# A change to a kernel

A Trainium2 kernel in raw Bass. Each change is traced through the code before it is run; then its result is given, and at the end why.

## The inputs

The reference program's inputs, by name, type and shape:

~~~text
x: float32 [8, 256, 256]
ctx_1024: float32 [8, 77, 256]
L0_attn_W_qkv: float32 [256, 768]
L0_attn_W_proj: float32 [256, 256]
L0_attn_b_proj: float32 [256]
L0_xattn_wq: float32 [256, 256]
L0_xattn_bq: float32 [256]
L0_xattn_wk: float32 [256, 256]
L0_xattn_bk: float32 [256]
L0_xattn_wv: float32 [256, 256]
L0_xattn_bv: float32 [256]
L0_xattn_wo: float32 [256, 256]
L0_xattn_bo: float32 [256]
L0_ffn_Wg: float32 [8, 256]
L0_ffn_W1: float32 [8, 682, 256]
L0_ffn_W2: float32 [8, 682, 256]
L0_ffn_W3: float32 [8, 256, 682]
L1_attn_ln_gamma: float32 [256]
L1_attn_ln_beta: float32 [256]
L1_attn_Wq: float32 [256, 1024]
L1_attn_Wk: float32 [256, 1024]
L1_attn_Wv: float32 [256, 1024]
L1_attn_Wo: float32 [1024, 256]
L1_xattn_Wv: float32 [16, 16]
L1_xattn_Wk: float32 [16, 16]
L1_xattn_Wq: float32 [16, 16]
L1_xattn_Wo: float32 [256, 256]
L1_xattn_bo: float32 [256]
L1_ffn_Wr: float32 [8, 256]
L1_ffn_W1: float32 [8, 1024, 256]
L1_ffn_b1: float32 [8, 1024]
L1_ffn_W2: float32 [8, 256, 1024]
L1_ffn_b2: float32 [8, 256]
~~~

## The kernel

This version passes the check below. Parts that the changes do not touch are left out, as marked.

~~~python
import math
from contextlib import ExitStack
import concourse.bass as bass
from concourse import mybir
P = 128
ALU = mybir.AluOpType
ACT = mybir.ActivationFunctionType
AX = mybir.AxisListType
F32 = mybir.dt.float32
BF16 = mybir.dt.bfloat16
I32 = mybir.dt.int32
U32 = mybir.dt.uint32
B, S, D = 8, 256, 256
SC = 77
HEADS = 16
QT_N = S // P
DT = D // P
# ... lines 18 to 21 left out
EXPERTS = 8
TOP = 2
REGION = TILES
SPARES = QT_N * TOP + 1
TABLE_BLOCKS = EXPERTS * REGION + SPARES
TOKENS = B * S
TOKEN, GATE, FIRST_EXPERT, ROW = D, D + 1, D + 3, D + 4
def count(per_block, n, j):
    return (n + 1) * per_block + j + 1
def idle_products(eng, out, ident, n):
    for _ in range(n):
        eng.matmul(out[:, 0:P], ident[:, :], ident[:, :], start=True, stop=True)
def attention_crossed(nc, name, env, q_scale, wq, wk, wv, wo, bq, bk, bv, bo, w_landed, route, experts):
    X, ident, neg_half, eps = env["X"], env["ident"], env["neg_half"], env["eps"]
    half_mask, one_row, half_ones = env["half_mask"], env["one_row"], env["half_ones"]
    ctx_in, ct = env["ctx_in"], env["ct"]
    turn_ctx = route["turn_ctx"]
    DH, GROUPS, CHUNKS, HALVES = 16, 4, 2, 2
    BANKS = 7
    PITCH = 144
    units = B * CHUNKS
    K_GROUPS = [(0, 3), (3, 6), (6, 8)]
    START = [[], [(-2, "r1")]]
# ... lines 45 to 47 left out
    FIRST = [("c", g) for g in range(3) if turn_ctx] + [("b", 0)] * (bv is not None) + [("k", 0, 0), ("k", 1, 0), ("v", 0), ("x", 0), ("q", 0)]
# ... lines 49 to 81 left out
    with ExitStack() as stack:
        def sb(n, shape, dt=F32):
            return stack.enter_context(nc.sbuf_tensor(f"{name}_{n}", shape, dt))
        used = []
        def sem(n):
            used.append(nc.alloc_semaphore(f"{name}_{n}"))
            return used[-1]
# ... lines 89 to 96 left out
        bv_wide = sb("bv_wide", [P, DT, P]) if bv is not None else None
# ... lines 98 to 132 left out
        experts["place_banks"](ring, expert_banks)
# ... lines 134 to 166 left out
        def expert_bank_free(eng, which, c=0):
            i = expert_banks["h"][c] if which == "h" else expert_banks[which]
            wait_left(eng, last_turn[i])
        def rows(r):
            return slice(2 * DH * r, 2 * DH * (r + 1))
        def batches_of(t):
            b0, b1 = K_GROUPS[t[-1]]
            return b0, b1, b1 - b0
        def even_odd(v):
            return v.rearrange("p (a two) (half d) -> p a (two half) d", two=2, half=2)[:, :, 0::3, :]
        with nc.Block() as block:
            @block.sync
            def _(eng):
                for b in range(B):
                    eng.wait_ge(added, b + 1)
                    tiles = slice(b * QT_N, (b + 1) * QT_N)
                    eng.dma_start(route["sums"].rearrange("(t p) d -> p t d", p=P)[:, tiles, :], X[:, tiles, :]).then_inc(route["kept"], 16)
                    if b == FULL_BY[0]:
                        experts["first_loads"](eng)
                    for i, last in enumerate(FULL_BY):
                        if b == last + 1:
                            for par in range(2):
                                eng.wait_ge(scattered[par], ((last - par) // 2 + 1) * 64)
                            experts["load_early"](eng, i)
                for sc in scattered:
                    eng.wait_ge(sc, B // 2 * 64)
                experts["sync"](eng)
            @block.vector
            def _(eng):
# ... lines 196 to 256 left out
                def choose(b):
# ... lines 258 to 269 left out
                    for k in range(TOP):
                        ins = eng.tensor_tensor(chosen[:, k, :, :], route["experts"][:, :].unsqueeze(1).to_broadcast([P, QT_N, EXPERTS]),
# ... lines 272 to 275 left out
                    eng.tensor_copy(xr[:, par, :, TOKEN], route["from_end"][:, b * QT_N:(b + 1) * QT_N])
                def slots(b):
                    par, taken = b % 2, route["taken"]
# ... lines 279 to 292 left out
                for w in range(HALVES):
                    for c in range(CHUNKS):
                        if bk is None:
                            eng.memset(k_bias[:, c, w:w + 1], 0.0).then_inc(built, 1)
                            eng.tensor_copy(k_top[:, c, w:w + 1], one_row[:, w:w + 1]).then_inc(built, 1)
                        else:
                            eng.tensor_tensor(k_bias[:, c, w:w + 1], bk[:, c:c + 1], half_mask[:, w:w + 1], ALU.mult).then_inc(built, 1)
# ... lines 300 to 302 left out
                if bv is not None:
                    eng.tensor_copy(bv_wide[:, :, :], bv[:, :].unsqueeze(2).to_broadcast([P, DT, P])).then_inc(built, 1)
# ... lines 305 to 308 left out
                if bv is not None:
                    eng.wait_ge(made, events.index(("b", 0)) + 1)
                    eng.tensor_tensor(bo[:, :], bo[:, :], bank("b", 0)[:, 0:D], ALU.add).then_inc(bias_out, 1)
                eng.wait_ge(cleared, 4)
                maximum(0)
                for u in range(units):
# ... lines 315 to 320 left out
                    if c == 0:
                        if b + 2 < B:
                            norm(b + 2)
                        if b >= 3:
                            slots(b - 3)
                            for i, last in enumerate(FULL_BY):
                                if b - 3 == last:
                                    experts["snapshot"](eng, last)
# ... lines 329 to 338 left out
                x = experts["vector_parts"](eng)
# ... lines 340 to 343 left out
                for c in range(1, experts["chunks"]):
# ... lines 345 to 355 left out
                for c in range(2, experts["chunks"]):
# ... lines 357 to 360 left out
                route["list_blocks"](eng)
                x["token_and_gate"](1)
                x["out"](1, EARLY[1][0])
                for n in range(2, len(EARLY)):
                    for c in range(experts["chunks"]):
# ... lines 366 to 372 left out
            @block.scalar
            def _(eng):
# ... lines 375 to 391 left out
                def take(t):
                    if t[0] in "bo":
# ... lines 394 to 400 left out
                    if t[0] == "r2" and t[1] < B - 2:
                        eng.wait_ge(apart_done, t[1] + 1)
                        eng.activation(odds[:, :], apart[:, :], ACT.Exp).then_inc(odds_done, 1)
# ... lines 404 to 415 left out
                    elif t[0] == "q":
                        b = t[1]
                        raw = q_raw[b % 2]
                        if bq is None:
                            ins = eng.activation(raw[:, :, :], halves, ACT.Copy, scale=float(q_scale))
                        else:
                            for c in range(CHUNKS):
                                ins = eng.activation(raw[:, c, :], halves[:, c, :], ACT.Identity, bias=bq[:, c:c + 1], scale=float(q_scale))
# ... lines 424 to 445 left out
                def exponential(u, r):
# ... lines 447 to 449 left out
                    eng.activation(prob[u % 2][0:SC, r, :], bank("p", u, r)[0:SC, :], ACT.Exp).then_inc(exp_done, 1)
                for s, v in w_landed:
# ... lines 452 to 475 left out
                x = experts["scalar_parts"](eng)
# ... lines 477 to 480 left out
                for c in range(1, experts["chunks"]):
# ... lines 482 to 491 left out
                for c in range(2, experts["chunks"]):
# ... lines 493 to 495 left out
                for n in range(2, len(EARLY)):
                    for c in range(experts["chunks"]):
# ... lines 498 to 501 left out
            @block.gpsimd
            def _(eng):
# ... lines 504 to 518 left out
                def bias(b):
                    xb = X[:, b * QT_N:(b + 1) * QT_N, :]
                    eng.wait_ge(xn_done, b + 1)
                    eng.tensor_tensor(xb, xb, bo[:, :].unsqueeze(1).to_broadcast([P, QT_N, D]), ALU.add).then_inc(biased, 1)
                def odds_of(b):
                    eng.wait_ge(apart_done, b + 1)
                    eng.wait_ge(slot_done, b)
                    eng.tensor_tensor(odds[:, :], env["e"][:, 0:QT_N], apart[:, :], ALU.pow).then_inc(odds_done, 1)
                def send(b, tiles=range(QT_N)):
                    par = b % 2
                    eng.wait_ge(slot_done, b + 1)
                    if b == 0:
                        for s, v in route["zeroed"]:
                            eng.wait_ge(s, v)
                    for i, last in enumerate(FULL_BY):
                        if b == last + 1 and tiles[0] == 0:
                            eng.wait_ge(*experts["early_landed"][i])
                    for q in tiles:
                        for k in range(TOP):
                            eng.indirect_dma_start(route["table"], bass.IndirectOffsetOnAxis(ap=slot_i[:, par, q, k:k + 1], axis=0),
# ... lines 539 to 545 left out
                for s, v in w_landed:
                    eng.wait_ge(s, v)
                if bv is not None:
# ... lines 549 to 560 left out
                x = experts["pool_parts"](eng)
# ... lines 562 to 573 left out
            @block.tensor
            def _(eng):
                for s, v in w_landed:
                    eng.wait_ge(s, v)
                if turn_ctx:
                    eng.wait_ge(*route["ctx_landed"])
                def make(t):
# ... lines 581 to 588 left out
                    elif t[0] == "b":
                        eng.wait_ge(built, 10)
                        for d in range(DT):
                            ins = eng.matmul(out[:, 0:D], bv_wide[:, d, :], wo[:, d, :], start=(d == 0), stop=(d == DT - 1))
                    elif t[0] == "k":
# ... lines 594 to 596 left out
                        for d in range(DT):
                            ins = eng.matmul(out[:, 0:n * SC], wk[:, d, t[1] * P:(t[1] + 1) * P], ct[:, d, b0:b1, :].rearrange("p b k -> p (b k)"),
                                             start=(d == 0), stop=(d == DT - 1))
                    elif t[0] == "v":
                        if turn_ctx and t[1] == 0:
                            wait_out(eng, "c", 2)
                        for d in range(DT):
                            ins = eng.matmul(out[0:SC, 0:D], ct[:, d, t[1], :], wv[:, d, :], start=(d == 0), stop=(d == DT - 1))
# ... lines 605 to 609 left out
                    elif t[0] == "q":
                        wait_out(eng, "x", t[1])
                        for c in range(CHUNKS):
                            for d in range(DT):
                                ins = eng.matmul(out[:, c * S:(c + 1) * S], wq[:, d, c * P:(c + 1) * P], xt[:, d, :], start=(d == 0), stop=(d == DT - 1))
                    elif t[0] == "o":
                        last = t[1] == B - 1
                        eng.wait_ge(o_out, CHUNKS * (t[1] + 1) - last)
                        for q in range(QT_N):
                            if last:
                                eng.wait_ge(last_out, q + 1)
                            for c in range(CHUNKS):
                                ins = eng.matmul(out[:, q * D:(q + 1) * D], o_t[:, c, q * P:(q + 1) * P], wo[:, c, :], start=(c == 0), stop=(c == 1))
# ... lines 623 to 629 left out
                    elif t[0] == "r1":
                        wait_out(eng, "r0", t[1])
                        for q in range(QT_N):
                            for d in range(DT):
                                ins = eng.matmul(out[:, q * EXPERTS:(q + 1) * EXPERTS], xr_t[:, d, q * P:(q + 1) * P], route["wr"][:, d, :],
                                                 start=(d == 0), stop=(d == DT - 1))
                    else:
                        eng.wait_ge(both_done, t[1] + 1)
                        w = QT_N * EXPERTS
                        for a, m in enumerate((route["before"], route["ones"])):
# ... lines 640 to 709 left out
                x = experts["tensor_parts"](eng)
                chunks = experts["chunks"]
# ... lines 712 to 734 left out
                make(("r2", B - 1))
                x["down"](1)
                for n in range(2, len(EARLY)):
                    for c in range(chunks):
                        x["up"](n, c)
                    if n + 1 < len(EARLY):
                        x["turn"](n + 1)
                    x["down"](n)
                x["rest"]()
        nc.clear_and_free_semaphores(used + experts["sems"])
        nc.all_engine_barrier()
def attention_banded(nc, name, env, q_scale, wq, wk, wv, wo, bo, x_landed, qk_landed, rest_landed, prologue, other_loads, epilogue):
    X, ident, neg_half, eps = env["X"], env["ident"], env["neg_half"], env["eps"]
    consts = prologue["consts"]
    DH, GROUPS, UNITS = 16, 4, 4
    W = S - HALF_WINDOW
    KT = S // P
    first_key = (0, HALF_WINDOW)
    BANKS = 7
    START = [[], [], [], [(1, "v")]]
# ... lines 755 to 772 left out
    with ExitStack() as stack:
        def sb(n, shape, dt=F32):
            return stack.enter_context(nc.sbuf_tensor(f"{name}_{n}", shape, dt))
        used = []
        def sem(n):
            used.append(nc.alloc_semaphore(f"{name}_{n}"))
            return used[-1]
# ... lines 780 to 824 left out
        with nc.Block() as block:
            @block.sync
            def _(eng):
                prologue["tokens"](eng)
                other_loads(eng)
            @block.vector
            def _(eng):
                eng.wait_ge(consts, prologue["heads_made"])
                for v in range(2):
                    other = slice(DH * (1 - v), DH * (1 - v) + 1)
                    eng.tensor_reduce(mask[:, v:v + 1], env["hmask16"][:, v::2], AX.X, ALU.add).then_inc(built, 1)
# ... lines 836 to 841 left out
                eng.tensor_scalar(scale[:, :], mask[:, :], float(q_scale), None, ALU.mult).then_inc(built, 1)
# ... lines 843 to 927 left out
            @block.scalar
            def _(eng):
                prologue["weights"](eng)
                eng.preload_act_table(ACT.Exp)
                def take(b, e):
                    if e not in "xqv":
                        return
                    eng.wait_ge(made, events.index((b, e)) + 1)
                    src = bank("e", b, e)[:, :].rearrange("p (c s) -> p c s", c=2)
                    if e == "x":
                        ins = eng.activation(xt[:, :, :], src, ACT.Copy)
                    elif e == "q":
                        eng.wait_ge(built, 10)
                        for v in range(2):
                            ins = eng.activation(q_m[b % 2][v][:, :, :], src, ACT.Identity, bias=none[:, 0:1], scale=scale[:, v:v + 1])
                    else:
                        eng.wait_ge(cleared, 2)
                        for t in range(KT):
                            ins = eng.activation(odd_even(v_s[b % 2][:, t, :, :]), src[:, t, :].rearrange("p (a two d) -> p a two d", two=2, d=DH),
                                                 ACT.Copy)
                    ins.then_inc(out_scalar, 1)
                def exponential(u, r):
                    eng.wait_ge(turned, u * GROUPS + r + 1)
                    if u >= 2:
                        eng.wait_ge(values_done, u - 1)
                    eng.activation(prob[u % 2][:, r, :, :], bank("p", u, r)[:, 0:KT * W].rearrange("p (t w) -> p t w", t=KT),
                                   ACT.Exp).then_inc(exp_done, 1)
                for e in FIRST:
                    take(0, e)
                for e in REST:
                    take(*e)
                for u in range(units):
                    for e in of(START, u) + of(MID, u):
                        take(*e)
                    for r in range(GROUPS):
                        exponential(u, r)
                    for e in of(END, u):
                        take(*e)
                epilogue(eng)
            @block.gpsimd
            def _(eng):
                def spread(b):
                    eng.wait_ge(var_done, b + 1)
                    eng.tensor_tensor(veps[:, :], mv[:, :, 1], eps[:, 0:QT_N], ALU.add).then_inc(veps_done, 1)
                    eng.wait_ge(veps_done, b + 1)
                    eng.tensor_tensor(rstd[:, :], veps[:, :], neg_half[:, 0:QT_N], ALU.pow).then_inc(rstd_done, 1)
                def window(u, r):
                    eng.wait_ge(exp_done, u * GROUPS + r + 2)
                    for t in range(KT):
                        for sign, cols in ((1, slice(0, HALF_WINDOW * (1 + t))), (-1, slice(HALF_WINDOW * (1 + t), W))):
                            n = cols.stop - cols.start
                            p = prob[u % 2][:, r:r + 2, t, cols]
                            base = HALF_WINDOW * (1 - t) + cols.start if sign == 1 else HALF_WINDOW * (1 + t) - cols.start
                            ins = eng.affine_select(out=p, in_=p, compare_op=ALU.is_ge, fill=0.0, base=base,
                                                    pattern=[[0, 2], [sign, n]], channel_multiplier=-sign)
                    ins.then_inc(banded, 1)
                def bias(b):
                    xb = X[:, b * QT_N:(b + 1) * QT_N, :]
                    eng.wait_ge(xn_done, b + 1)
                    eng.tensor_tensor(xb, xb, bo[:, :].unsqueeze(1).to_broadcast([P, QT_N, D]), ALU.add).then_inc(biased, 1)
                prologue["heads"](eng)
                spread(0)
                prologue["window"](eng)
                spread(1)
                prologue["others"](eng)
                eng.wait_ge(*rest_landed)
                for u in range(units):
                    if u % UNITS == 0:
                        bias(u // UNITS)
                    for r in range(0, GROUPS, 2):
                        window(u, r)
                    if u % UNITS == 1 and u // UNITS + 2 < B:
                        spread(u // UNITS + 2)
            @block.tensor
            def _(eng):
                eng.wait_ge(consts, prologue["heads_made"])
                def make(b, e):
# ... lines 1005 to 1011 left out
                    elif e == "o":
                        eng.wait_ge(o_out, 2 * (b + 1))
                        for q in range(QT_N):
                            for c in range(2):
                                ins = eng.matmul(out[:, q * D:(q + 1) * D], o_t[:, c, q * P:(q + 1) * P], wo[:, c, :], start=(c == 0), stop=(c == 1))
                    else:
                        eng.wait_ge(*(rest_landed if e == "v" else qk_landed))
                        wait_out(eng, b, "x")
                        for c in range(2):
                            for t in range(DT):
                                lhs, rhs = (xt[:, t, c * P:(c + 1) * P], wv[:, t, :]) if e == "v" else (
                                    (wq if e == "q" else wk)[:, t, c * P:(c + 1) * P], xt[:, t, :])
# ... lines 1024 to 1027 left out
                def scores(u):
# ... lines 1029 to 1038 left out
                    for r in range(GROUPS):
                        eng.matmul(bank("s", u, r)[:, 0:QT_N * W], env["identb"][:, :], env["wmask"][:, :, :].rearrange("p q w -> p (q w)"),
# ... lines 1041 to 1092 left out
                        values(u - 1)
                    turned_scores(u)
                    if k % 2 == 1:
                        values(u - 1)
                    for e in of(END, u):
                        make(*e)
                values(units - 1)
                make(B - 1, "o")
        nc.clear_and_free_semaphores(used)
        nc.all_engine_barrier()
def attention_quads(nc, name, env, wq, wk, wv, wo, affine, q_scale, w_landed, x_back):
    X, ident, neg_half, eps = env["X"], env["ident"], env["neg_half"], env["eps"]
    gamma, beta = affine
    DH = 64
    QUAD = 4
    STEPS = HEADS // QUAD
    RING = 2 * QUAD
    KT = S // P
    FIRST = ["x", "q0", "k0"]
    REST = ["k1", "q1", "v0", "v1", "v2", "v3", "q2"]
    PLAN = [[[(0, "k2")], [(-1, "o0")], [(-1, "o1")], []],
# ... lines 1114 to 1121 left out
    on_scalar = [e[0] in "xq" for _, e in events]
    with ExitStack() as stack:
        def sb(n, shape, dt=F32):
            return stack.enter_context(nc.sbuf_tensor(f"{name}_{n}", shape, dt))
        used = []
        def sem(n):
            used.append(nc.alloc_semaphore(f"{name}_{n}"))
            return used[-1]
# ... lines 1130 to 1153 left out
            eng.wait_ge(taken_scalar if on_scalar[g] else taken_vector, sum(s == on_scalar[g] for s in on_scalar[:g + 1]))
        def nth(b, s):
            return b * STEPS + s + 1
        def after(b, s):
            return (b, s + 1) if s + 1 < STEPS else (b + 1, 0)
        def before(b, s):
            return (b, s - 1) if s else (b - 1, STEPS - 1)
        def head(b, s, k):
            return b * HEADS + s * QUAD + k
        with nc.Block() as block:
            @block.vector
            def _(eng):
                def norm(b, part):
                    tiles = range(b * QT_N, (b + 1) * QT_N)
                    if part == 0:
                        eng.wait_ge(x_back[b], 16)
                        for q, t in enumerate(tiles):
                            eng.bn_stats(stats[:, q, :], X[:, t, :]).then_inc(stats_done, 1)
                        eng.wait_ge(stats_done, (b + 1) * QT_N)
                        for q in range(QT_N):
# ... lines 1174 to 1243 left out
            @block.scalar
            def _(eng):
                def take(b, e):
# ... lines 1247 to 1251 left out
                    if e == "x":
                        for c in range(DT):
                            ins = eng.activation(xt[b % 2][:, c, :], src[:, c, :], ACT.Identity, bias=beta[:, c:c + 1], scale=gamma[:, c:c + 1])
                    else:
                        n = int(e[1])
                        ins = eng.activation(q_t[b % 2][:, 2 * n:2 * n + 2, :], src, ACT.Copy, scale=q_scale)
                    ins.then_inc(taken_scalar, 1)
                def exponentials(b, s, k):
                    j = head(b, s, k)
                    eng.wait_ge(max_done, j + 1)
                    for q in range(QT_N):
                        ins = eng.activation(prob[:, j % RING, q, :], ps_s[:, k, q * S:(q + 1) * S], ACT.Exp,
                                             bias=nmax[:, j % RING, q:q + 1], accum_out=total[:, j % RING, q:q + 1])
                    ins.then_inc(exp_done, 1)
                def out(b, s):
                    eng.wait_ge(values_done, nth(b, s))
                    eng.activation(o_t[b % 2][:, 2 * s:2 * s + 2, :], ps_o[:, :].rearrange("p (c s) -> p c s", c=2), ACT.Copy).then_inc(o_out, 1)
                def turned_out(b, s, k):
                    eng.wait_ge(turned, head(b, s, k) + 1)
                    eng.activation(prob_t[s % 2][:, k, :], ps_t[:, :], ACT.Copy).then_inc(odd_out, 1)
                for e in FIRST:
                    take(0, e)
                for k in range(2):
                    exponentials(0, 0, k)
                for e in REST[:2]:
                    take(0, e)
                for k in range(2, QUAD):
                    exponentials(0, 0, k)
                for e in REST[2:]:
# ... lines 1281 to 1300 left out
            @block.gpsimd
            def _(eng):
                def spread(b):
                    eng.wait_ge(var_done, b + 1)
                    eng.tensor_tensor(veps[:, :], mv[:, :, 1], eps[:, 0:QT_N], ALU.add).then_inc(veps_done, 1)
                    eng.wait_ge(veps_done, b + 1)
                    eng.tensor_tensor(rstd[:, :], veps[:, :], neg_half[:, 0:QT_N], ALU.pow).then_inc(rstd_done, 1)
                def normalise(b, s, pair):
                    j = head(b, s, 2 * pair)
                    eng.wait_ge(rtot_done, 2 * nth(b, s) - 1 + pair)
                    v = prob[:, j % RING:j % RING + 2, :, :].rearrange("p h q s -> p (h q) s")
                    r = rtot[:, j % RING:j % RING + 2, :].rearrange("p h q -> p (h q)")
                    eng.tensor_tensor(v, v, r.unsqueeze(2).to_broadcast([P, 2 * QT_N, S]), ALU.mult).then_inc(norm_done, 1)
                for b in range(2):
                    spread(b)
                for pair in range(2):
                    normalise(0, 0, pair)
                for b, s in steps:
                    nxt = after(b, s)
                    if nxt[0] < B:
                        for pair in range(2):
                            normalise(*nxt, pair)
                    if s == 2 and b + 2 < B:
                        spread(b + 2)
            @block.tensor
            def _(eng):
                for s, v in w_landed:
                    eng.wait_ge(s, v)
                def make(b, e):
# ... lines 1330 to 1341 left out
                    else:
                        taken(eng, (b, "x"))
                        n = int(e[1])
                        for c in range(1 if e[0] == "v" else 2):
                            for t in range(DT):
                                if e[0] == "v":
                                    ins = eng.matmul(bank, xt[b % 2][:, t, n // 2 * P:n // 2 * P + P], wv[:, t, n % 2 * 512:n % 2 * 512 + 512],
                                                     start=(t == 0), stop=(t == DT - 1))
                                else:
                                    c0 = (2 * n + c) * P
                                    ins = eng.matmul(bank[:, c * S:(c + 1) * S], (wq if e[0] == "q" else wk)[:, t, c0:c0 + P], xt[b % 2][:, t, :],
# ... lines 1353 to 1394 left out
                def projection(b, q):
                    eng.wait_ge(o_out, nth(b, STEPS - 1))
                    for p in range(HEADS // 2):
                        ins = eng.matmul(ps_o[:, q * D:(q + 1) * D], o_t[b % 2][:, p, q * P:(q + 1) * P], wo[:, p, :],
# ... lines 1399 to 1410 left out
                        scores(*nxt)
                    if (b, s) != (0, 0):
                        values(*before(b, s))
                    for k in range(QUAD):
                        turn(b, s, k)
                        for e in plan(b, s, k):
                            make(*e)
                values(B - 1, STEPS - 1)
                for q in range(QT_N):
                    projection(B - 1, q)
        nc.clear_and_free_semaphores(used)
        nc.all_engine_barrier()
MAX_BLOCKS = TILES * TOP + EXPERTS
ROWS = TABLE_BLOCKS * P
LISTED = MAX_BLOCKS + 2
def expert_weights(nc, stack, name, columns, tiles, wa, wd, b1=None, b2=None):
    def sb(n, shape):
        return stack.enter_context(nc.sbuf_tensor(f"{name}_{n}", shape, F32))
    w = dict(up=[sb(f"w_up{i}", [P, DT, columns]) for i in range(2)],
             down=[sb(f"w_down{i}", [P, tiles, D]) for i in range(2)],
             b_up=[sb(f"b_up{i}", [P, tiles]) for i in range(2)] if b1 is not None else None,
# ... lines 1432 to 1444 left out
def block_list(nc, stack, name, env, route):
    def tb(n, shape, dt=F32):
        return stack.enter_context(nc.sbuf_tensor(f"{name}_{n}", shape, dt))
# ... lines 1448 to 1453 left out
    spare = env["scratch"]
    past = spare[:, 0:LISTED * (EXPERTS - 1)].rearrange("p (n e) -> p n e", e=EXPERTS - 1)
    which, table8 = (spare[:, 512 - EXPERTS * EXPERTS * k:512 - EXPERTS * EXPERTS * (k - 1)].rearrange("p (a b) -> p a b", a=EXPERTS) for k in (1, 2))
# ... lines 1457 to 1459 left out
    link_v, made, ordered = (nc.alloc_semaphore(f"{name}_{n}") for n in ("link_v", "made", "ordered"))
# ... lines 1461 to 1463 left out
    def inner(v):
# ... lines 1465 to 1472 left out
    def count_tokens(eng):
        linked(eng, eng.tensor_tensor(tokens[:, :], route["taken"][:, :], env["regions"][:, :], ALU.subtract))
    def order(eng):
        ids = route["experts"][:, :]
# ... lines 1477 to 1479 left out
        linked(eng, eng.tensor_tensor(table8[:, :, :], outer(by_place[:, :]), inner(by_place[:, :]), ALU.is_gt))
        linked(eng, eng.tensor_reduce(rank[:, :], table8[:, :, :], AX.X, ALU.add))
        linked(eng, eng.tensor_tensor(which[:, :, :], inner(ids), outer(rank[:, :]), ALU.is_equal))
        in_order(eng, expert[:, :], ids)
        eng.tensor_copy(expert_i[:, :], expert[:, :]).then_inc(ordered, 1)
    def snapshot(eng, last):
        if last == FULL_BY[0]:
# ... lines 1487 to 1490 left out
        for k, (e, i) in enumerate(EARLY):
            if FULL_BY[e] == last:
                eng.tensor_scalar(full[:, k:k + 1], by_place[:, e:e + 1], float((i + 1) * P), None, ALU.is_ge)
    def compute(eng):
        early_experts = len(FULL_BY)
# ... lines 1496 to 1507 left out
        linked(eng, eng.tensor_tensor_scan(cum_f[:, 1:EXPERTS + 1], env["ones"][:, 0:EXPERTS], blocks_f[:, :], 0.0,
# ... lines 1509 to 1514 left out
        linked(eng, eng.tensor_tensor(past[:, :, :], env["numbers"][:, 0:LISTED].unsqueeze(2).to_broadcast(shape),
# ... lines 1516 to 1518 left out
        linked(eng, eng.tensor_reduce(list_f[:, :], past[:, :, :], AX.X, ALU.add))
        linked(eng, eng.tensor_scalar(list_f[:, :], list_f[:, :], start[:, 0:1], None, ALU.add))
        linked(eng, eng.tensor_scalar(done[:, :], done[:, :], float(P), None, ALU.mult))
        linked(eng, eng.tensor_tensor(by_place[:, :], by_place[:, :], done[:, :], ALU.subtract))
        eng.tensor_tensor(list_i[:, :], list_f[:, :], env["numbers"][:, 0:LISTED], ALU.add).then_inc(made, 1)
    route["list_blocks"] = compute
    return dict(blocks=blocks_i, base=base_i, list=list_i, expert=expert, expert_i=expert_i, left=by_place, full=full, snapshot=snapshot,
                made=made, ordered=ordered, sems=[link_v, made, ordered])
EARLY = [(0, 0), (0, 1), (1, 0), (1, 1)]
FULL_BY = [3, 4]
GATED_FULL = 5
GATED_TAIL = 42
TAIL_AT = 64
GATED_COLUMNS = (2 * GATED_FULL + 1) * P
GATED_TILES = GATED_FULL + 1
PLAIN_TILES = 8
def moe(nc, inner, name, env, gated, weights, listed, route=None, afterwards=None):
    ident = env["ident"]
    CHUNKS = 3 if gated else 4
    n_w = weights["loads"]
    E = len(EARLY)
    used = list(listed["sems"])
    def sem(n):
        used.append(nc.alloc_semaphore(f"{name}_{n}"))
        return used[-1]
# ... lines 1544 to 1549 left out
    def tb(n, shape, dt=F32):
        return inner.enter_context(nc.sbuf_tensor(f"{name}_{n}", shape, dt))
    table = route["table"]
    blocks_i, base_i, list_i, expert_i = listed["blocks"], listed["base"], listed["list"], listed["expert_i"]
# ... lines 1554 to 1556 left out
        banks.update(h=[ring[:, i, :] for i in where["h"]], y=ring[:, where["y"], :], x=ring[:, where["x"], :])
    w_up, w_down, b_up, b_down = (weights[k] for k in ("up", "down", "b_up", "b_down"))
    weights_landed = weights["landed"]
    rows = tb("rows", [P, ROW])
    spare = env["ctx_in"][:, :, :].rearrange("p b d -> p (b d)")
    early_rows = [spare[:, n * ROW:(n + 1) * ROW] for n in range(E)]
    early_landed = [sem(f"early_landed{i}") for i in range(len(FULL_BY))]
    of_expert = sum(e == 0 for e, _ in EARLY) * 16
# ... lines 1565 to 1568 left out
    turn, carried = tb("turn", [P, 1]), sem("carried")
    about_taken, linked_v = sem("about_taken"), sem("linked_v")
    rows_t = tb("rows_t", [P, DT, P])
    mid = spare[:, E * ROW:E * ROW + CHUNKS * 2 * P].rearrange("p (c s) -> p c s", c=CHUNKS) if gated else None
# ... lines 1573 to 1577 left out
    cleared, through = sem("cleared"), sem("through")
    def experts_loop(eng, body, after=None):
        def experts(pair):
            for par in range(2):
# ... lines 1582 to 1584 left out
                with eng.Fori(0, count_e) as i:
                    n = nc.s_assert_within(base_e + i, 0, MAX_BLOCKS - 1, skip_runtime_bounds_check_because=
                                           "the experts' block counts sum to MAX_BLOCKS at most")
                    body(n, par, pair, i, e)
                if after and pair is not last:
                    after(e, par)
        last = EXPERTS // 2 - 1
        with eng.Fori(0, last if after else last + 1) as pair:
            experts(pair)
        if after:
            experts(last)
    def load_weights(eng, e, par):
        weights["load"](eng, eng.value_load(expert_i[0:1, bass.ds(e, 1)], min_val=0, max_val=EXPERTS - 1), par)
    def first_loads(eng):
        eng.wait_ge(listed["ordered"], 1)
# ... lines 1600 to 1606 left out
    def sync(eng):
        eng.wait_ge(listed["made"], 1)
# ... lines 1609 to 1612 left out
        eng.wait_ge(rows_turned, count(1, E, 0))
        eng.wait_ge(about_taken, count(1, E, 0))
        load(1)
        def body(n, par, pair, place, e):
            eng.wait_ge(rows_turned, count(1, n + E + 1, 0))
            eng.wait_ge(about_taken, count(1, n + E + 1, 0))
            load(n + 2)
            eng.wait_ge(y_done, count(1, n + E, 0))
            eng.sem_inc(through, 1)
        experts_loop(eng, body, after=lambda e, par: load_weights(eng, e + 2, par))
        last = eng.value_load(base_i[0:1, EXPERTS:EXPERTS + 1], min_val=EXPERTS, max_val=MAX_BLOCKS)
        eng.wait_ge(rows_landed, (last + 2) * 16)
        eng.sem_inc(through, 1)
        if afterwards:
            eng.wait_ge(y_stored, (last + E + 1) * 16)
            eng.sem_inc(through, 1)
            afterwards(eng)
    def pool_parts(eng):
        def start():
            eng.dma_start(table[(TABLE_BLOCKS - 1) * P:TABLE_BLOCKS * P, :], route["zero"][:, 0, :]).then_inc(y_stored, 16)
            eng.memset(turn[:, :], 0.0).then_inc(carried, 1)
        def carry(n):
            eng.wait_ge(carried, n + 1)
            eng.tensor_tensor(turn[:, :], env["eps"][:, 0:1], env["eps"][:, 0:1], ALU.add).then_inc(carried, 1)
        def add(n):
            if isinstance(n, int) and n == 0:
                eng.wait_ge(route["kept"], 16 * B)
            eng.wait_ge(y_done, count(1, n, 0))
            carry(n)
            eng.indirect_dma_start(route["sums"], bass.IndirectOffsetOnAxis(ap=token[:, 0:1], axis=0), y[:, :], None,
                                   bounds_check=TOKENS - 1, oob_is_err=False, compute_op=ALU.add).then_inc(y_stored, 16)
        def rest():
            eng.wait_ge(listed["made"], 1)
            experts_loop(eng, lambda n, par, pair, place, e: add(n + E))
            last = eng.value_load(base_i[0:1, EXPERTS:EXPERTS + 1], min_val=EXPERTS, max_val=MAX_BLOCKS)
            eng.wait_ge(y_stored, (last + E + 1) * 16)
            carry(last + E)
        return dict(start=start, add=add, rest=rest)
    def tensor_parts(eng):
        ps_h, ps_y, ps_x = banks["h"], banks["y"], banks["x"]
        def start():
            for s, n in ((rows_turned, 1), (up_done, CHUNKS), (down_done, 1)):
                eng.sem_inc(s, n)
        def turn(n, tile):
            eng.wait_ge(rows_ready, count(1, n - 1, 0))
            for c in range(DT):
                ins = eng.transpose(ps_x[:, c * P:(c + 1) * P], tile[:, c * P:(c + 1) * P], ident[:, :])
# ... lines 1660 to 1663 left out
        def turn_rows(n):
            eng.wait_ge(rows_landed, (n + 1) * 16)
            turn(n + E, rows)
# ... lines 1667 to 1692 left out
        def body(n, par, pair, place, e):
            eng.wait_ge(weights_landed[par], (pair + 1) * (16 * n_w))
            eng.wait_ge(rows_ready, count(1, n + E, 0))
            for c in range(CHUNKS):
                up(n + E, par, c)
            turn_rows(n + 1)
            for c in range(CHUNKS):
                down(n + E, par, c)
        def rest():
            turn_rows(0)
            eng.wait_ge(listed["made"], 1)
            experts_loop(eng, body)
        return dict(start=start, turn=turn_early, up=up_early, down=down_early, rest=rest)
    def scalar_parts(eng):
        ps_h, ps_x = banks["h"], banks["x"]
        def start():
            eng.preload_act_table(ACT.Silu if gated else ACT.Gelu)
# ... lines 1710 to 1737 left out
        def body(n, par, pair, place, e):
            if not gated:
                eng.wait_ge(weights_landed[par], (pair + 1) * (16 * n_w))
                eng.wait_ge(down_done, count(1, n + E - 1, 0))
            for c in range(CHUNKS):
                hidden(n + E, par, c)
            rows_out(n + E + 1)
        def rest():
            rows_out(E)
            eng.wait_ge(listed["made"], 1)
            experts_loop(eng, body)
        return dict(start=start, rows_out=rows_out, hidden=hidden_early, rest=rest)
    def vector_parts(eng):
# ... lines 1751 to 1773 left out
        def read_early(n):
            eng.wait_ge(about_taken, count(1, n, 0))
            eng.tensor_tensor(from_end[:, :], about[:, TOKEN - D:TOKEN - D + 1], listed["full"][:, n:n + 1], ALU.mult)
            gates(n, listed["expert"][:, EARLY[n][0]:EARLY[n][0] + 1])
        def read_about(n, place, e):
            eng.wait_ge(about_taken, count(1, n + E, 0))
            at = nc.s_assert_within(place, 0, REGION - 1, skip_runtime_bounds_check_because="an expert has REGION blocks at most")
            eng.tensor_scalar(from_end[:, :], env["row_numbers"][:, bass.ds(at, 1)], listed["left"][:, bass.ds(e, 1)],
                              about[:, TOKEN - D:TOKEN - D + 1], ALU.is_lt, ALU.mult)
            gates(n + E, listed["expert"][:, bass.ds(e, 1)])
# ... lines 1784 to 1811 left out
        def body(n, par, pair, place, e):
            if gated:
                for c in range(CHUNKS):
                    gate_hidden(n + E, c)
# ... lines 1816 to 1819 left out
            token_and_gate(n + E)
            out(n + E, par)
# ... lines 1822 to 1826 left out
    return dict(place_banks=place_banks, chunks=CHUNKS, early_landed=[(x, of_expert) for x in early_landed], snapshot=listed["snapshot"],
                first_loads=first_loads, load_early=load_early, sync=sync,
                pool_parts=pool_parts, tensor_parts=tensor_parts, scalar_parts=scalar_parts, vector_parts=vector_parts, sems=used)
OUT_NAME = "out_0_dram"
def decoder(nc, a):
    with ExitStack() as stack:
        def sb(n, shape, dt=F32):
            return stack.enter_context(nc.sbuf_tensor(n, shape, dt))
        def sem(n):
            return nc.alloc_semaphore(n)
        X = sb("X", [P, TILES, D])
# ... lines 1838 to 1843 left out
        env = dict(X=X, ident=ident, identb=identb, hmask16=hmask16, half_mask=half_mask, one_row=one_row, half_ones=half_ones,
                   ctx_in=ctx_in, ct=ct, e=natural, wmask=wmask, neg_half=neg_half, eps=eps)
        before, ones = sb("before", [P, P]), sb("ones", [P, P])
        numbers, regions = sb("numbers", [P, LISTED]), sb("regions", [P, EXPERTS])
        env.update(ones=ones, numbers=numbers, regions=regions)
        zero = sb("zero", [P, 1, ROW])
        row_numbers, from_end = sb("row_numbers", [P, TABLE_BLOCKS]), sb("from_end", [P, TILES])
        env.update(row_numbers=row_numbers)
# ... lines 1852 to 1854 left out
        env.update(scratch=wq0[:, :, :].rearrange("p t n -> p (t n)"))
        wq1, wk1, wv1 = sb("wq1", [P, DT, D]), sb("wk1", [P, DT, D]), sb("wv1", [P, DT, D])
        wo1, bo1, bv1 = sb("wo1", [P, DT, D]), sb("bo1", [P, D]), sb("bv1", [P, DT])
        bq1, bq1s, bk1 = sb("bq1", [P, DT]), sb("bq1s", [P, DT]), sb("bk1", [P, DT])
# ... lines 1859 to 1861 left out
        wq2, wk2, wv2, wo2 = sb("wq2", [P, DT, 1024]), sb("wk2", [P, DT, 1024]), sb("wv2", [P, DT, 1024]), sb("wo2", [P, 8, D])
        w2_landed = sem("w2_landed")
        gamma, beta = sb("gamma", [P, DT]), sb("beta", [P, DT])
        consts, cleared, halves, ctx_landed = sem("consts"), sem("cleared"), sem("halves"), sem("ctx_landed")
        x_first, x_second, x_rest = sem("x_first"), sem("x_second"), sem("x_rest")
        w0_landed, w0_rest, w1_landed, w3_landed = sem("w0_landed"), sem("w0_rest"), sem("w1_landed"), sem("w3_landed")
        wr_landed, ln_landed = sem("wr_landed"), sem("ln_landed")
        bias_scaled, zeroed = sem("bias_scaled"), sem("zeroed")
        kept, x_back = [sem(f"kept{i}") for i in range(2)], [sem(f"x_back{b}") for b in range(B)]
# ... lines 1871 to 1945 left out
        prologue = dict(consts=consts, heads_made=9, window_made=14, heads=heads, window=window, others=others, vector=vector_constants,
                        weights=first_weights, tokens=first_tokens)
        def later_loads(eng):
# ... lines 1949 to 1952 left out
            for dst, w in ((wq1, "wq1"), (wk1, "wk1"), (wv1, "wv1"), (wo1, "wo1")):
                eng.dma_start(dst[:, :, :], tiled(a[w])).then_inc(w1_landed, 16)
            column(bq1, a["bq1"], w1_landed)
            column(bk1, a["bk1"], w1_landed)
            column(bv1, a["bv1"], w1_landed)
            row(bo1, a["bo1"], w1_landed)
            eng.dma_start(ctx_in[0:SC, :, :], a["ctx"].rearrange("b s d -> s b d")).then_inc(ctx_landed, 16)
            for dst, w in ((wq2, "wq2"), (wk2, "wk2"), (wv2, "wv2"), (wo2, "wo2")):
                eng.dma_start(dst[:, :, :], tiled(a[w])).then_inc(w2_landed, 16)
# ... lines 1962 to 1964 left out
            for dst, w in ((wr0, "wr0"), (wr1, "wr1")):
                eng.dma_start(dst[:, :, :], tiled(a[w])).then_inc(wr_landed, 16)
            column(gamma, a["gamma"], ln_landed)
            column(beta, a["beta"], ln_landed)
            for dst, w in ((wq3, "wq3"), (wk3, "wk3"), (wv3, "wv3")):
                for h in range(HEADS):
                    r = h % 8 * 16
                    eng.dma_start(dst[r:r + 16, h // 8, h * 16:(h + 1) * 16], a[w]).then_inc(w3_landed, 16)
            eng.dma_start(wo3[:, :, :], tiled(a["wo3"])).then_inc(w3_landed, 16)
            row(bo3, a["bo3"], w3_landed)
        W1, W3 = 8 * 16, (3 * HEADS + 2) * 16
        routes = [dict(wr=wr, taken=t, experts=numbers[:, 0:EXPERTS], before=before, ones=ones, from_end=from_end,
                       table=table, zero=zero, zeroed=((zeroed, 16),), sums=sums, kept=k, turn_ctx=turn, ctx_landed=(ctx_landed, 16))
                  for turn, wr, t, sums, k in ((True, wr0, taken[0], sums0, kept[0]), (False, wr1, taken[1], a["out"].rearrange("b s d -> (b s) d"), kept[1]))]
        def scale_bias(eng):
            eng.wait_ge(w1_landed, W1)
            eng.activation(bq1s[:, :], bq1[:, :], ACT.Copy, scale=16 ** -0.5).then_inc(bias_scaled, 1)
            eng.wait_ge(bias_scaled, 1)
        attention_banded(nc, "L0a", env, 16 ** -0.5, wq0, wk0, wv0, wo0, bo0, ((x_first, 16), (x_second, 16), (x_rest, 16)),
                         (w0_landed, 32), (w0_rest, 48), prologue, later_loads, scale_bias)
        def load_tokens(eng):
            summed = sums0.rearrange("(t p) d -> p t d", p=P)
            for b in range(B):
                tiles = slice(b * QT_N, (b + 1) * QT_N)
                eng.dma_start(X[:, tiles, :], summed[:, tiles, :]).then_inc(x_back[b], 16)
        with ExitStack() as inner:
            weights = expert_weights(nc, inner, "L0f", GATED_COLUMNS, GATED_TILES, a["w12_0"], a["w3_0"])
            listed = block_list(nc, inner, "L0r", env, routes[0])
            experts = moe(nc, inner, "L0f", env, True, weights, listed, route=routes[0], afterwards=load_tokens)
            attention_crossed(nc, "L0x", env, 16 ** -0.5, wq1, wk1, wv1, wo1, bq1s, bk1, bv1, bo1,
                              ((w1_landed, W1), (wr_landed, 32)), routes[0], experts)
        attention_quads(nc, "L1a", env, wq2, wk2, wv2, wo2, (gamma, beta), 1 / 8, ((w2_landed, 64), (ln_landed, 32)), x_back)
        with ExitStack() as inner:
            weights = expert_weights(nc, inner, "L1f", PLAIN_TILES * P, PLAIN_TILES, a["w1_1"], a["w2_1"], a["b1_1"], a["b2_1"])
            listed = block_list(nc, inner, "L1r", env, routes[1])
            experts = moe(nc, inner, "L1f", env, False, weights, listed, route=routes[1])
            attention_crossed(nc, "L1x", env, D ** -0.5, wq3, wk3, wv3, wo3, None, None, None, bo3,
                              ((w3_landed, W3),), routes[1], experts)
def kernel(**inputs):
    import numpy as np
    import concourse.bacc as bacc
    from concourse.bass_utils import run_bass_kernel_spmd
    i = {k: np.asarray(v) for k, v in inputs.items()}
    qkv = i["L0_attn_W_qkv"]
    full = GATED_FULL * P
    up0 = np.zeros((EXPERTS, D, GATED_COLUMNS), np.float32)
    for at, tail_at, w in ((0, TAIL_AT, i["L0_ffn_W1"]), (full, 0, i["L0_ffn_W2"])):
        up0[:, :, at:at + full] = w[:, 0:full].transpose(0, 2, 1)
# ... lines 2013 to 2015 left out
    laid = {
# ... lines 2017 to 2019 left out
        "wq1": i["L0_xattn_wq"].T, "wk1": i["L0_xattn_wk"].T, "wv1": i["L0_xattn_wv"].T, "wo1": i["L0_xattn_wo"].T,
        "bq1": i["L0_xattn_bq"], "bk1": i["L0_xattn_bk"], "bv1": i["L0_xattn_bv"], "bo1": i["L0_xattn_bo"],
        "wr0": i["L0_ffn_Wg"].T, "w12_0": up0, "w3_0": down0,
        "gamma": i["L1_attn_ln_gamma"], "beta": i["L1_attn_ln_beta"],
        "wq2": i["L1_attn_Wq"], "wk2": i["L1_attn_Wk"], "wv2": i["L1_attn_Wv"], "wo2": i["L1_attn_Wo"],
# ... lines 2025 to 2039 left out
~~~

## The check

Each version is built for the chip and then run in the instruction-level simulator with its race detector on. The run must end, and the outputs must be finite and agree with the reference within bounds. A version can fail by a data race, a semaphore race, a deadlock, NaN or inf, wrong values, a read of memory that it has not written, or a refusal by the build. The simulator fills memory that was never written with NaN and refuses most reads of bytes that still belong to an earlier tile. The race detector takes semaphore waits and drains, with what follows from them, as order. Queue order serves between TensorE's matmuls and transposes, except in the row-tile case below; on another engine it does not order a compute instruction's write after an earlier compute instruction's read, whatever the distance. It also counts as data races, when nothing orders them, two engines on one PSUM bank and 32-partition quadrant, reads included; two matmuls from different row tiles of one tiling mode into one bank and quadrant; and two Pool instructions in which different Q7 cores both read or both write the same 16 partitions, the cores being counted from each operand's start partition. A wait on an engine's compute instruction covers its earlier compute instructions. Most reads of SBUF or PSUM bytes last written under another tensor's name are refused, padding included.

## Change 1, to the kernel above

~~~diff
--- before.py
+++ after.py
@@ -1525,7 +1525,7 @@
     return dict(blocks=blocks_i, base=base_i, list=list_i, expert=expert, expert_i=expert_i, left=by_place, full=full, snapshot=snapshot,
                 made=made, ordered=ordered, sems=[link_v, made, ordered])
 EARLY = [(0, 0), (0, 1), (1, 0), (1, 1)]
-FULL_BY = [3, 4]
+FULL_BY = [0, 0]
 GATED_FULL = 5
 GATED_TAIL = 42
 TAIL_AT = 64
~~~

### Trace

1. The diff has one hunk: `FULL_BY = [3, 4]` becomes `[0, 0]`. It touches the sync loop's `first_loads` and `load_early` triggers, the waits on `scattered[par]`, the `snapshot` calls on Vector, the `early_landed` waits in Pool's `send`, `early_landed`'s length, and through `snapshot` the semaphore `ordered` and the tensors `expert`, `expert_i`, `by_place` and `full`. No shape changes: the length stays 2.

2. Lengths. `early_landed = [sem(...) for i in range(len(FULL_BY))]` is still two semaphores. `of_expert` comes from `EARLY` and is 2*16 = 32. `early_experts = len(FULL_BY)` stays 2. This closes.

3. Sync loop. At b=0 it waits `added` 1, stores X, then `b == FULL_BY[0]` holds and `first_loads` waits `ordered` >= 1. At b=1 it waits `added` 2, stores, then for i=0 and i=1 (`b == last + 1` both times) it waits `scattered[0]` >= (0//2+1)*64 = 64 and `scattered[1]` >= (-1//2+1)*64 = 0, then calls `load_early(eng, 0)` and `load_early(eng, 1)`. The zero wait is right, as no odd batch should have been sent. For b=7 nothing special happens.

4. Is there a cycle? `ordered` comes from Vector at attention batch 3, after `slots(0)`. In the old schedule `first_loads` at b=3 waited for `slots(3)` at batch 6, the same distance of three batches. Sync's held-back work includes the stores counted by `kept`; the printed wait on `kept` is `eng.wait_ge(route["kept"], 16 * B)` in `add(0)`, late. Pool's `send(1)` waits both `early_landed`, which need `added` 2 and `send(0)`'s scatters. `send(1)` itself needs `slot_done` 2, from Vector's batch 4, after `added` 2 should be due. No cycle appears in the printed lines.

5. Table reads against scatters. Early loads read the table after batch 0's four scatters (64). `send(1)` holds with `if b == last + 1 and tiles[0] == 0` until both loads have landed, and later sends follow on the same Pool stream. Batch 2 cannot add to `scattered[0]` before the wait of 64 is served. The DMA completion rule in the Trainium skill, "DMA: Bandwidth & Descriptors", says the full count means landed data. This closes.

6. Would too few tokens give wrong values? After 256 tokens there are 512 choices, so an expert often lacks 128 or 256 rows. `full[:, k:k+1]` compares `by_place` with (i+1)*P, and `read_early` multiplies the token column by it. An unfilled block is masked, and `compute` subtracts `done` times P from `by_place`. Unwritten rows rest on the zeroing that `send(0)` waits for. Nothing printed shows a wrong value.

7. Snapshot on Vector. At b=3, c=0 the lines `for i, last in enumerate(FULL_BY): if b - 3 == last: experts["snapshot"](eng, last)` run. Before, this gave `snapshot(3)` at b=6 and `snapshot(4)` at b=7. Now both entries match at b=3, so `snapshot(0)` is emitted twice, back to back.

8. Inside it, `if last == FULL_BY[0]:` was true only for the first call and is now true for both. Its body is left out, but `order` is the routine that increments `ordered`, which `first_loads` needs at this time, and no printed line calls it elsewhere. So the guarded once-only branch ordering the experts is emitted twice. Does a second emission hurt?

9. `order` ends with `in_order(eng, expert[:, :], ids)` and `eng.tensor_copy(expert_i[:, :], expert[:, :]).then_inc(ordered, 1)`. The first copy brings `ordered` to 1, the second to 2. Sync passes `eng.wait_ge(listed["ordered"], 1)` after the first and reads `expert_i[0:1, bass.ds(e, 1)]` by `value_load` in the weight loads. Vector meanwhile runs the second `order` and writes `expert_i` again. Does Vector wait for Sync between them? The `linked` chain is Vector's own, and both calls sit adjacent in one Python loop. Sync's wait value 1 does not cover the second copy. The second write and Sync's reads of `expert_i` are therefore unordered.

10. Values survive this, since the second order sees the same `taken` counts, but the detector judges order, not bytes. `full` is also written twice, for k=0..3 each time; its reader is Vector itself, later. Early row buffers in `ctx_in` are loaded after `added` 2, well past the turned context.

11. Ranking: the `expert_i` rewrite against Sync's register loads is present on every schedule, as nothing orders them. Hang and wrong values found no support. The reservation is the hidden body of the `if`. The forecast is a data race on `expert_i`.

Verdict before the run: it fails with a data race (chance of passing: 10 in 100).

### Result

The version failed with a data race.

~~~text
RaceCondition: Single-core race (core 0)
WRITE(L0r_expert_i) without proper synchronization with prior op READ(L0r_expert_i) which is SP_sequencer instruction #85, but this WRITE is only synchronized with SP_sequencer instructions through #81.
Prior Instruction I-3549 :  SP TensorLoad wait:S[L0r_ordered]>=1 out=[R[SP_tmp_load_L0r_expert_i_3548]] in=[dt.int32@L0r_expert_i_set:[[8, 1], [1, 1]]] 
Current Instruction I-4238 : DVE TensorCopy wait:S[L0r_link_v]>=18 out=[dt.int32@L0r_expert_i_set:[[8, 128], [1, 8]]] in=[dt.float32@L0r_expert_set:[[8, 128], [1, 8]]]  update:S[L0r_ordered]++1
  Fi
~~~

## Trying a fix

Step 9 found it: SP read I-3549, behind `L0r_ordered` >= 1, against DVE write I-4238, the repeated `expert_i` copy. The message is cut after "Fi". One `snapshot` call already covers every `EARLY` entry through its `FULL_BY[e] == last` test, so calling once per batch removes the rewrite.

~~~diff
--- before.py
+++ after.py
@@ -324,7 +324,6 @@
                         if b >= 3:
                             slots(b - 3)
-                            for i, last in enumerate(FULL_BY):
-                                if b - 3 == last:
-                                    experts["snapshot"](eng, last)
+                            if b - 3 in FULL_BY:
+                                experts["snapshot"](eng, b - 3)
                     else:
                         if b >= 2:
~~~

The membership test is true once, at loop batch 3, so `order` is emitted once and `ordered` stops at 1 before Sync reads. The single call still writes all four columns of `full`, and both layers share the line. The remaining risk is the early loads after batch 0: blocks rarely full, masked rows, and left-out waits or bounds that could hide a second fault. The printed masks and waits favour passing. Chance of passing: 83 in 100.

The patched version passed the check.

The pass confirms that one `snapshot` call at b=3 suffices in the simulator, and that no second fault hid behind the race; the patched version was not run on a chip. The patch cures the fault: it removes the duplicate write, adds no wait and keeps `FULL_BY = [0, 0]`. That `order` is emitted inside `snapshot` rests on left-out lines, though the message supports it. No other printed place needs mending.

## Why change 1 failed

The deciding rule comes from the message: a write needs synchronization with an earlier read by another engine. The Trainium skill, "Trainium Architecture — The Big Picture", likewise calls unsynced concurrent access a real hazard. Before the change the two entries differed, so only the first `snapshot` met the guard and no second copy existed for Sync's reads to race with.

Whether a chip would be harmed is unclear: if the second ordering gives the same bytes, the reads are unaffected.

The trace in hindsight. Steps 7 to 9 decided it, and they hold. Step 8 inferred that the guarded body calls `order`; the increment of `L0r_ordered` in the message bears this out. Step 10's "since the second order sees the same `taken` counts" rests on left-out lines, and the runs do not settle it. Steps 4 to 6, on a cycle, table reads and masked blocks, are borne out under the check: the patched version keeps both entries at 0 and passed.

To carry over. When entries of a schedule list are made equal, check every `== list[0]` guard that was meant to fire once: a repeated body may rewrite a buffer that another engine reads after the first increment.
